# A change to a kernel

A Trainium2 kernel in Tile for eight cores. Each change is traced through the code before it is run; then its result is given, and at the end why.

## The inputs

From the reference program:

~~~python
kernel_name = 'mk_adj_resnorm_d2_adj_r2_8bfd2a'
~~~

The reference program's inputs, by name, type and shape, before any split over the cores:

~~~text
x: bfloat16 [2048, 128]
adj: bfloat16 [2048, 2048]
L0_gnn_gat_W: bfloat16 [3, 128, 128]
L0_gnn_gat_a: bfloat16 [3, 256, 1]
L0_gnn_edge_Wih: bfloat16 [384, 128]
L0_gnn_edge_Whh: bfloat16 [384, 128]
L0_gnn_edge_bih: bfloat16 [384]
L0_gnn_edge_bhh: bfloat16 [384]
L0_gnn_node_Wih: bfloat16 [384, 128]
L0_gnn_node_Whh: bfloat16 [384, 128]
L0_gnn_node_bih: bfloat16 [384]
L0_gnn_node_bhh: bfloat16 [384]
L1_gnn_W: bfloat16 [128, 128]
L1_gnn_b: bfloat16 [128]
~~~

## The kernel

This version passes the check below.

~~~python
import concourse.bass as bass
from concourse import mybir
from concourse.masks import make_identity
F32 = mybir.dt.float32
BF = mybir.dt.bfloat16
ALU = mybir.AluOpType
AF = mybir.ActivationFunctionType
AX = mybir.AxisListType
ET = mybir.EngineType
GROUPS = [list(range(8))]
BIG = 1.0e30
def input_shard_spec():
    return {"adj": (("core_a", "core_b", "hbm"), None)}
def kernel(tc, ins, outs):
    nc = tc.nc
    V, S, T, G, Y = nc.vector, nc.scalar, nc.tensor, nc.gpsimd, nc.sync
    out = outs[0][:]
    ins = {k: v[:] for k, v in ins.items()}
    adj, x = ins["adj"], ins["x"]
    with tc.sbuf_pool(name="sb", bufs=1) as P, tc.psum_pool(name="ps", bufs=1) as PS:
        def sb(name, shape, dt=F32):
            return P.tile(shape, dt, name=name)
        E = [PS.tile([128, 2, 512], F32, name="E%d" % k) for k in range(2)]
        g = PS.tile([128, 512], F32, name="g")
        def tp():
            return PS.tile([128, 1024], BF, name="tp", tag="tp", bufs=3)
        early = tc.manual_schedule(engines={ET.PE, ET.DVE, ET.Activation, ET.Pool, ET.SP})
        early.__enter__()
        zz = sb("zz", [128, 512], BF)
        V.memset(zz[:].bitcast(mybir.dt.uint32), 0)
        dumm = sb("dumm", [128, 2])
        S.activation(out=dumm[:], in_=zz[:, 0:2], func=AF.Exp)
        idb = sb("idb", [128, 128], BF)
        make_identity(nc, idb[:])
        W = sb("W", [128, 3, 128], BF)
        ar = sb("ar", [128, 128], BF)
        V.memset(ar[:].bitcast(mybir.dt.uint32), 0)
        G.dma_start(out=ar[0:6, :], in_=ins["L0_gnn_gat_a"].rearrange("h (s k) o -> (h s) (k o)", s=2))
        adj_v = adj.rearrange("(p b) j -> p b j", b=2)
        Ac = []
        x_v = x.rearrange("(r q b) c -> q r b c", q=128, b=2)
        H = sb("H", [128, 8, 2, 128], BF)
        def load_a(r0, r1):
            t = sb("A%d" % r0, [128, 2, (r1 - r0) * 256], BF)
            Ac.append((r0, r1, t))
            Y.dma_start(out=t[:], in_=adj_v[:, :, r0 * 256:r1 * 256])
        Y.dma_start(out=W[:], in_=ins["L0_gnn_gat_W"].rearrange("h c k -> c h k"))
        Y.dma_start(out=H[:, 0:4], in_=x_v[:, 0:4])
        Y.dma_start(out=H[:, 4:8], in_=x_v[:, 4:8])
        load_a(0, 1)
        load_a(1, 2)
        load_a(2, 4)
        pid_s = S.partition_id()
        dgb = sb("dgb", [128, 2], BF)
        S.dma_start(out=dgb[:], in_=adj.rearrange("r c -> (r c)")[bass.ds(pid_s * 256, 255 * 2049 + 1)][bass.ds(0, 256, step=2049)].rearrange("(p b) -> p b", b=2))
        xo = sb("xo", [128, 2, 128], BF)
        S.dma_start(out=xo[:], in_=x[bass.ds(pid_s * 256, 256), :].rearrange("(p b) c -> p b c", b=2))
        load_a(4, 6)
        load_a(6, 7)
        load_a(7, 8)
        wraw = {}
        for nm in ("edge_Wih", "edge_Whh", "node_Wih", "node_Whh"):
            wraw[nm] = sb(nm, [128, 3, 128], BF)
            Y.dma_start(out=wraw[nm][:], in_=ins["L0_gnn_" + nm].rearrange("(g p) c -> p g c", p=128))
        w1raw = sb("w1raw", [128, 128], BF)
        Y.dma_start(out=w1raw[:], in_=ins["L1_gnn_W"])
        b1b = sb("b1b", [128, 128], BF)
        Y.dma_start(out=b1b[:], in_=ins["L1_gnn_b"].partition_broadcast(128))
        ones2 = sb("ones2", [128, 128], BF)
        G.memset(ones2[:], 1.0)
        BR = {}
        for side in ("edge", "node"):
            BR[side] = sb("BR" + side, [128, 512], BF)
            G.memset(BR[side][:].bitcast(mybir.dt.uint32), 0)
            bih = ins["L0_gnn_%s_bih" % side].unsqueeze(0)
            bhh = ins["L0_gnn_%s_bhh" % side].unsqueeze(0)
            G.dma_start(out=BR[side][0:1, 0:384], in_=bih)
            G.dma_start(out=BR[side][1:2, 0:256], in_=bhh[:, 0:256])
            G.dma_start(out=BR[side][1:2, 384:512], in_=bhh[:, 256:384])
        mhalf = sb("mhalf", [128, 2])
        G.memset(mhalf[:], -0.5)
        ones_col = sb("ones_col", [128, 1], BF)
        V.memset(ones_col[:], 1.0)
        pid_v = V.partition_id()
        pid_g = G.partition_id()
        idf = sb("idf", [128, 128])
        V.tensor_copy(out=idf[:], in_=idb[:])
        SEL = sb("SEL", [128, 36], BF)
        with nc.allow_low_precision("exact 0/1"):
            V.tensor_reduce(out=SEL[:], in_=idb[:, 0:108].rearrange("p (m k) -> p m k", k=3), op=ALU.add, axis=AX.X)
        DM = sb("DM", [128, 2, 256], BF)
        V.memset(DM[:].rearrange("p b k -> p (b k)").bitcast(mybir.dt.uint32), 0)
        for b in range(2):
            V.tensor_scalar(out=DM[:, b, bass.ds(b, 128, step=2)], in0=idb[:], scalar1=2.0 * BIG, scalar2=None, op0=ALU.mult)
        def warm(n, cols=512):
            for _ in range(n):
                T.matmul(E[1][:, 1, 0:cols], zz[:, 0:128], zz[:, 0:cols], start=True, stop=True)
        warm(5)
        AT = sb("AT", [128, 16, 256], BF)
        PM = sb("PM", [128, 2, 16, 256], BF)
        GWT = sb("GWT", [128, 3, 128], BF)
        aT = sb("aT", [128, 6], BF)
        hT = sb("hT", [128, 16, 128], BF)
        WS = sb("WS", [128, 6, 3], BF)
        wr = sb("wr", [128, 6])
        u = sb("u", [128, 16, 6])
        ur = sb("ur", [128, 16, 6])
        U3 = sb("U3", [128, 16, 9, 3], BF)
        uo = sb("uo", [128, 2, 27], BF)
        cU = sb("cU", [128, 2, 18], BF)
        dg = sb("dg", [128, 2])
        dsg = sb("dsg", [128, 3, 2])
        def tr_a(r):
            t = tp()
            c0, ca = [(c[0], c[2]) for c in Ac if c[0] <= r < c[1]][0]
            for k in range(2):
                for b in range(2):
                    T.transpose(t[:, k * 256 + b * 128:k * 256 + (b + 1) * 128], ca[:, b, bass.ds((r - c0) * 256 + k, 128, step=2)], idb[:])
            dst = AT[:, 2 * r:2 * r + 2, :].rearrange("p k i -> p (k i)")
            S.copy(out=dst, in_=t[:, 0:512])
        def pm(r, n=1):
            rows = slice(2 * r, 2 * (r + n))
            V.tensor_scalar(out=PM[:, 0, rows, :], in0=AT[:, rows, :], scalar1=0.0, scalar2=None, op0=ALU.is_gt)
            (G if r == 0 else V).tensor_scalar(out=PM[:, 1, rows, :], in0=AT[:, rows, :], scalar1=0.0, scalar2=None, op0=ALU.is_lt)
        ep_ps = [E[0][:, 0, 0:18], E[0][:, 1, 0:18]]
        def mm_e(r):
            for blk in (2 * r, 2 * r + 1):
                for s in range(2):
                    for b in range(2):
                        T.matmul(ep_ps[b], PM[:, s, blk, b * 128:(b + 1) * 128], U3[:, blk].rearrange("p k s -> p (k s)")[:, s * 9:s * 9 + 18],
                                 start=(blk == 0 and s == 0), stop=(blk == 15 and s == 1))
        def tr_h(q):
            t = E[q][:, 1, :].bitcast(BF)
            for k in range(8):
                blk = q * 8 + k
                T.transpose(t[:, k * 128:(k + 1) * 128], H[:, blk // 2, blk % 2, :], idb[:])
            dst = hT[:, q * 8:q * 8 + 8, :].rearrange("p k c -> p (k c)")
            if q:
                S.copy(out=dst, in_=t)
            else:
                V.tensor_copy(out=dst, in_=t)
        def fold_a():
            t = tp()
            for h in range(3):
                T.transpose(t[:, h * 128:(h + 1) * 128], W[:, h, :], idb[:])
            t2 = tp()
            T.transpose(t2[:, 0:128], ar[:], idb[:])
            S.copy(out=GWT[:].rearrange("p h c -> p (h c)"), in_=t[:, 0:384])
            V.tensor_scalar(out=aT[:], in0=t2[:, 0:6], scalar1=-1.0, scalar2=None, op0=ALU.mult)
        def fold_a2():
            wp = PS.tile([128, 512], F32, name="wp", tag="tp", bufs=3)
            for h in range(3):
                T.matmul(wp[:, bass.ds(h, 2, step=3)], GWT[:, h, :], aT[:, 2 * h:2 * h + 2], start=True, stop=True)
            V.tensor_copy(out=WS[:, :, 0], in_=wp[:, 0:6])
            V.tensor_tensor(out=wr[:], in0=wp[:, 0:6], in1=WS[:, :, 0], op=ALU.subtract)
            V.tensor_copy(out=WS[:, :, 1], in_=wr[:])
            V.tensor_tensor(out=WS[:, :, 2], in0=wr[:], in1=WS[:, :, 1], op=ALU.subtract)
        up_ = {}
        def mm_u(q):
            if q == 0:
                up_[0] = PS.tile([128, 512], F32, name="u3p", tag="tp", bufs=3)
            for blk in range(q * 8, q * 8 + 8):
                T.matmul(up_[0][:, blk * 18:(blk + 1) * 18], hT[:, blk, :], WS[:].rearrange("p k s -> p (k s)"), start=True, stop=True)
        def u_a():
            V.tensor_reduce(out=u[:], in_=up_[0][:, 0:288].rearrange("p (t k s) -> p t k s", t=16, s=3), op=ALU.add, axis=AX.X)
        def u_split():
            yield V.tensor_copy(out=U3[:, :, 0:6, 0], in_=u[:])
            yield V.tensor_tensor(out=ur[:], in0=u[:], in1=U3[:, :, 0:6, 0], op=ALU.subtract)
            yield V.tensor_copy(out=U3[:, :, 0:6, 1], in_=ur[:])
            yield V.tensor_tensor(out=U3[:, :, 0:6, 2], in0=ur[:], in1=U3[:, :, 0:6, 1], op=ALU.subtract)
            yield V.tensor_copy(out=U3[:, :, 6:9, :].rearrange("p t k s -> p t (k s)"), in_=U3[:, :, 0:3, :].rearrange("p t k s -> p t (k s)"))
        def diag():
            G.tensor_copy(out=dg[:], in_=dgb[:])
            G.tensor_scalar(out=dsg[:, 0, :], in0=dg[:], scalar1=0.0, scalar2=-1.0, op0=ALU.is_gt, op1=ALU.mult)
            G.tensor_scalar(out=dsg[:, 1, :], in0=dg[:], scalar1=0.0, scalar2=-1.0, op0=ALU.is_lt, op1=ALU.mult)
        cV = sb("cV", [128, 2, 18], BF)
        def own():
            G.tensor_copy(out=uo[:], in_=U3[:, bass.ds(pid_g * 2, 2)].rearrange("p t k s -> p t (k s)"))
            for b in range(2):
                G.tensor_scalar(out=cU[:, b], in0=uo[:, b, 0:18], scalar1=dsg[:, 0, b:b + 1], scalar2=None, op0=ALU.mult)
                G.tensor_scalar(out=cV[:, b], in0=uo[:, b, 9:27], scalar1=dsg[:, 1, b:b + 1], scalar2=None, op0=ALU.mult)
        warm(3, 256)
        fold_a()
        tr_h(0)
        fold_a2()
        tr_h(1)
        tr_a(0)
        mm_u(0)
        mm_u(1)
        u_a()
        tr_a(1)
        pm(0)
        us = u_split()
        next(us)
        diag()
        tr_a(2)
        pm(1)
        next(us)
        tr_a(3)
        next(us)
        pm(2, 2)
        next(us)
        next(us)
        own()
        tr_a(4)
        tr_a(5)
        pm(4, 2)
        mm_e(0)
        tr_a(6)
        mm_e(1)
        tr_a(7)
        mm_e(2)
        mm_e(3)
        pm(6)
        mm_e(4)
        mm_e(5)
        for c in (cU, cV):
            for b in range(2):
                T.matmul(ep_ps[b], idb[:], c[:, b], start=False, stop=False)
        mm_e(6)
        pm(7)
        mm_e(7)
        PAY1 = sb("PAY1", [128, 2, 6, 3], BF)
        EC = sb("EC", [128, 8, 36], BF)
        ep = sb("ep", [128, 2, 6])
        le = sb("le", [128, 2, 6])
        lr = sb("lr", [128, 2, 6])
        V.tensor_reduce(out=ep[:], in_=E[0][:, :, 0:18].rearrange("p b (k s) -> p b k s", s=3), op=ALU.add, axis=AX.X)
        V.scalar_tensor_tensor(out=le[:], in0=ep[:], scalar=0.2, in1=ep[:], op0=ALU.mult, op1=ALU.min)
        V.tensor_copy(out=PAY1[:, :, :, 0], in_=le[:])
        V.tensor_tensor(out=PAY1[:, :, :, 1], in0=le[:], in1=PAY1[:, :, :, 0], op=ALU.subtract)
        V.tensor_tensor(out=lr[:], in0=le[:], in1=PAY1[:, :, :, 0], op=ALU.subtract)
        V.tensor_tensor(out=PAY1[:, :, :, 2], in0=lr[:], in1=PAY1[:, :, :, 1], op=ALU.subtract)
        with tc.collective(replica_groups=GROUPS, shared_outs=[EC[:]], sems=1) as cc:
            inc = cc.remote_dma_broadcast_einops(EC[:], PAY1[:].rearrange("p b k s -> p (b k s)"),
                                                 remote_sem=cc.sems[0], repeat="R p f -> S p R f")
            cc.wait_inc(cc.sems[0], inc, acquire=[EC[:]])
        WT = {nm: sb(nm + "T", [128, 384], BF) for nm in wraw}
        xoT = sb("xoT", [128, 2, 128], BF)
        W1T = sb("W1T", [128, 128], BF)
        w1c = sb("w1c", [128, 128], BF)
        w1m = sb("w1m", [128, 1])
        NB = sb("NB", [128, 2, 2048], BF)
        corr = sb("corr", [128, 2, 128], BF)
        dh = sb("dh", [128, 2, 2])
        hd = sb("hd", [128, 2, 128])
        for r0, r1, ca in Ac:
            V.tensor_scalar(out=NB[:, :, r0 * 256:r1 * 256], in0=ca[:], scalar1=0.0, scalar2=BIG, op0=ALU.is_le, op1=ALU.mult)
        for b in range(2):
            V.tensor_tensor(out=NB[:, b, bass.ds(pid_v * 256, 256)], in0=NB[:, b, bass.ds(pid_v * 256, 256)], in1=DM[:, b, :], op=ALU.add)
        G.tensor_scalar(out=dsg[:, 2, :], in0=dg[:], scalar1=-1.0, scalar2=None, op0=ALU.mult)
        for b in range(2):
            G.tensor_scalar(out=corr[:, b, :], in0=idb[:], scalar1=dsg[:, 2, b:b + 1], scalar2=None, op0=ALU.mult)
        G.tensor_scalar(out=dh[:, 0, :], in0=dg[:], scalar1=-0.5, scalar2=None, op0=ALU.mult)
        G.tensor_scalar(out=dh[:, 1, :], in0=dg[:], scalar1=0.5, scalar2=None, op0=ALU.mult)
        for b in range(2):
            G.tensor_scalar(out=hd[:, b, :], in0=xo[:, b, :], scalar1=dh[:, 1, b:b + 1], scalar2=None, op0=ALU.mult)
        nsT = sb("nsT", [128, 2, 128], BF)
        te = sb("te", [128, 2, 256])
        gen = sb("gen", [128, 2, 256])
        def edge_weights():
            for nm in ("edge_Wih", "edge_Whh"):
                t = tp()
                for k in range(3):
                    T.transpose(t[:, k * 128:(k + 1) * 128], wraw[nm][:, k, :], idb[:])
                if nm == "edge_Wih":
                    for b in range(2):
                        T.transpose(t[:, 384 + b * 128:512 + b * 128], xo[:, b, :], idb[:])
                    S.copy(out=xoT[:].rearrange("p b i -> p (b i)"), in_=t[:, 384:640])
                S.copy(out=WT[nm][:], in_=t[:, 0:384])
        def node_support():
            np_ = PS.tile([128, 512], F32, name="np_", tag="tp", bufs=3)
            ns = np_[:, 0:256]
            for blk in range(16):
                T.matmul(ns, H[:, blk // 2, blk % 2, :], AT[:, blk, :], start=(blk == 0), stop=False)
            for b in range(2):
                T.matmul(ns[:, b * 128:(b + 1) * 128], xo[:, b, :], corr[:, b, :], start=False, stop=(b == 1))
            S.copy(out=nsT[:].rearrange("p b i -> p (b i)"), in_=ns)
        def edge_gates(b):
            ge = PS.tile([128, 512], F32, name="ge", tag="tp", bufs=3)
            T.matmul(ge[:], ones2[:], BR["edge"][:], start=True, stop=False, skip_group_check=True)
            T.matmul(ge[:, 0:256], xoT[:, b, :], WT["edge_Whh"][:, 0:256], start=False, stop=False, skip_group_check=True)
            T.matmul(ge[:, 384:512], xoT[:, b, :], WT["edge_Whh"][:, 256:384], start=False, stop=False, skip_group_check=True)
            T.matmul(ge[:, 0:384], nsT[:, b, :], WT["edge_Wih"][:], start=False, stop=True, skip_group_check=True)
            S.activation(out=te[:, b], in_=ge[:, 0:256], func=AF.Tanh, scale=0.5)
            S.copy(out=gen[:, b], in_=ge[:, 256:512])
        edge_weights()
        node_support()
        warm(3)
        ETr = sb("ETr", [128, 3, 128], BF)
        ECf = EC[:].rearrange("p r k -> p (r k)")
        tE = tp()
        groups = ((0, 6), (6, 12), (12, 16))
        for k, (b0, b1) in enumerate(groups):
            T.transpose(tE[0:(b1 - b0) * 18, k * 128:(k + 1) * 128], ECf[:, b0 * 18:b1 * 18], idb[:])
        S.copy(out=ETr[0:108, 0:2].rearrange("p k i -> p (k i)"), in_=tE[0:108, 0:256])
        S.copy(out=ETr[0:72, 2], in_=tE[0:72, 256:384])
        def ebc(h, hf):
            for blk in range(hf * 8, hf * 8 + 8):
                k, m = blk // 6, blk % 6
                rows = 72 if k == 2 else 108
                T.matmul(E[hf][:, blk // 4 % 2, bass.ds((blk // 2 % 2) * 256 + blk % 2, 128, step=2)],
                         SEL[0:rows, m * 6 + h:m * 6 + h + 1].to_broadcast([rows, 128]), ETr[0:rows, k, :], start=True, stop=True, skip_group_check=True)
        mn = sb("mn", [128, 6])
        den = sb("den", [128, 6])
        rs = sb("rs", [128, 6])
        ME, AE, L, tt = {}, {}, {}, {}
        mh = sb("mh", [128, 6])
        def ttr(k, hf):
            if hf == 0:
                L[k] = P.tile([128, 2048], F32, name="L", tag="L", bufs=3)
            V.tensor_tensor_reduce(out=L[k][:, hf * 1024:(hf + 1) * 1024], in0=E[hf][:].rearrange("p k f -> p (k f)"),
                                   in1=NB[:, k % 2, hf * 1024:(hf + 1) * 1024], op0=ALU.add, op1=ALU.min, scale=1.0,
                                   scalar=mh[:, k:k + 1] if hf else 3.0e38, accum_out=(mn if hf else mh)[:, k:k + 1])
        den2 = sb("den2", [128, 2])
        def exp_(k, halves=False):
            ME[k] = P.tile([128, 2048], BF, name="ME", tag="ME", bufs=3)
            AE[k] = P.tile([128, 16, 128], BF, name="AE", tag="AE", bufs=4)
            if halves:
                for hf in range(2):
                    S.activation(out=ME[k][:, hf * 1024:(hf + 1) * 1024], in_=L[k][:, hf * 1024:(hf + 1) * 1024], func=AF.Exp, scale=-1.0,
                                 bias=mn[:, k:k + 1], accum_out=den2[:, hf:hf + 1])
            else:
                S.activation(out=ME[k][:], in_=L[k][:], func=AF.Exp, scale=-1.0, bias=mn[:, k:k + 1], accum_out=den[:, k:k + 1])
        def tr(k, hf):
            tt[k, hf] = t = tp()
            for m in range(8):
                blk = hf * 8 + m
                T.transpose(t[:, m * 128:(m + 1) * 128], ME[k][:, bass.ds((blk // 2) * 256 + blk % 2, 128, step=2)], idb[:])
        def mul_v(k, hf):
            V.tensor_tensor(out=AE[k][:, hf * 8:hf * 8 + 8, :], in0=tt[k, hf][:].rearrange("p (m i) -> p m i", i=128),
                            in1=AT[:, hf * 8:hf * 8 + 8, (k % 2) * 128:(k % 2 + 1) * 128], op=ALU.mult)
        MT = {}
        def cp(k, hf):
            MT[k, hf] = t = P.tile([128, 8, 128], BF, name="MT", tag="MT", bufs=4)
            S.copy(out=t[:].rearrange("p m i -> p (m i)"), in_=tt[k, hf][:])
        def mul_p(k, hf):
            G.tensor_tensor(out=AE[k][:, hf * 8:hf * 8 + 8, :], in0=MT[k, hf][:],
                            in1=AT[:, hf * 8:hf * 8 + 8, (k % 2) * 128:(k % 2 + 1) * 128], op=ALU.mult)
        Gn = sb("Gn", [128, 3, 256], BF)
        def gcol(k):
            c = (k // 2) % 2 * 256 + (k % 2) * 128
            return g[:, c:c + 128]
        def gmm(k, hf):
            for m in range(8):
                blk = hf * 8 + m
                T.matmul(gcol(k), H[:, blk // 2, blk % 2, :], AE[k][:, blk, :], start=False, stop=True, skip_group_check=True)
        def rsb_v(k):
            V.reciprocal(out=rs[:, k:k + 1], in_=den[:, k:k + 1])
        RB = {}
        def rsb(k):
            o = PS.tile([128, 512], F32, name="rbp", tag="tp", bufs=3)
            T.transpose(o[:, 0:128], rs[:, k:k + 1].to_broadcast([128, 128]), idf[:])
            RB[k] = t = P.tile([128, 128], F32, name="RB", tag="RB", bufs=6)
            S.copy(out=t[:], in_=o[:, 0:128])
        def gn_(k):
            o = gcol(k)
            V.tensor_tensor(out=Gn[:, k // 2, (k % 2) * 128:(k % 2 + 1) * 128], in0=o, in1=RB[k][:], op=ALU.mult)
        def edge_pool():
            ue = sb("ue", [128, 2, 128])
            ue2 = sb("ue2", [128, 2, 128])
            G.tensor_tensor(out=ue[:], in0=te[:, :, 0:128], in1=gen[:, :, 128:256], op=ALU.mult)
            G.tensor_tensor(out=ue[:], in0=ue[:], in1=gen[:, :, 128:256], op=ALU.add)
            G.tensor_tensor(out=ue2[:], in0=gen[:, :, 0:128], in1=gen[:, :, 0:128], op=ALU.add)
            G.tensor_tensor(out=ue[:], in0=ue[:], in1=ue2[:], op=ALU.add)
            return ue
        Y0 = sb("Y0", [128, 2, 128])
        ne = sb("ne", [128, 2, 128])
        VW = sb("VW", [128, 3, 384], BF)
        sc = sb("sc", [128, 2])
        r1 = sb("r1", [128, 2])
        req = sb("req", [128, 2])
        sbb = sb("sbb", [128, 2, 128])
        def weights_a():
            t = tp()
            for k in range(3):
                T.transpose(t[:, k * 128:(k + 1) * 128], wraw["node_Wih"][:, k, :], idb[:])
                T.transpose(t[:, 384 + k * 128:512 + k * 128], wraw["node_Whh"][:, k, :], idb[:])
            S.copy(out=WT["node_Wih"][:], in_=t[:, 0:384])
            S.copy(out=WT["node_Whh"][:], in_=t[:, 384:768])
        def weights_b():
            t = tp()
            T.transpose(t[:, 0:128], w1c[:], idb[:])
            V.tensor_copy(out=W1T[:], in_=t[:, 0:128])
        def vmm(h):
            vp = PS.tile([128, 512], F32, name="vp", tag="tp", bufs=3)
            T.matmul(vp[:, 0:384], GWT[:, h, :], WT["node_Wih"][:], start=True, stop=True)
            S.activation(out=VW[:, h, :], in_=vp[:, 0:384], func=AF.Copy, scale=1.0 / 3.0)
        def rowsum():
            vp = PS.tile([128, 512], F32, name="rp", tag="tp", bufs=3)
            for b in range(2):
                for blk in range(16):
                    T.matmul(vp[:, b:b + 1], AT[:, blk, b * 128:(b + 1) * 128], ones_col[:], start=(blk == 0), stop=(blk == 15))
            V.tensor_scalar(out=r1[:], in0=vp[:, 0:2], scalar1=1.0, scalar2=None, op0=ALU.add)
            V.tensor_scalar(out=req[:], in0=r1[:], scalar1=0.0, scalar2=None, op0=ALU.is_equal)
            V.tensor_tensor(out=r1[:], in0=r1[:], in1=req[:], op=ALU.add)
            G.tensor_tensor(out=sc[:], in0=r1[:], in1=mhalf[:], op=ALU.pow)
            V.tensor_scalar(out=req[:], in0=req[:], scalar1=-1.0, scalar2=1.0, op0=ALU.mult, op1=ALU.add)
            G.tensor_tensor(out=sc[:], in0=sc[:], in1=req[:], op=ALU.mult)
            for b in range(2):
                G.tensor_scalar(out=sbb[:, b, :], in0=b1b[:], scalar1=sc[:, b:b + 1], scalar2=None, op0=ALU.mult)
        def w1_center():
            V.tensor_reduce(out=w1m[:], in_=w1raw[:], op=ALU.add, axis=AX.X)
            V.tensor_scalar(out=w1m[:], in0=w1m[:], scalar1=-1.0 / 128, scalar2=None, op0=ALU.mult)
            V.tensor_scalar(out=w1c[:], in0=w1raw[:], scalar1=w1m[:], scalar2=None, op0=ALU.add)
        w_ = sb("w_", [128, 2, 128])
        w2_ = sb("w2_", [128, 2, 128])
        def edge_close():
            V.scalar_tensor_tensor(out=w_[:], in0=w_[:], scalar=0.5, in1=ne[:], op0=ALU.mult, op1=ALU.add)
            for b in range(2):
                V.scalar_tensor_tensor(out=Y0[:, b, :], in0=w_[:, b, :], scalar=dg[:, b:b + 1], in1=xo[:, b, :], op0=ALU.mult, op1=ALU.add)
        def edge_pool2():
            G.tensor_tensor(out=w_[:], in0=xo[:], in1=ne[:], op=ALU.subtract)
            G.tensor_tensor(out=w2_[:], in0=te[:, :, 128:256], in1=w_[:], op=ALU.mult)
            G.tensor_tensor(out=w_[:], in0=w_[:], in1=w2_[:], op=ALU.add)
        ebc(0, 0)
        ebc(0, 1)
        T.matmul(g[:], zz[:, 0:128], zz[:], start=True, stop=True, skip_group_check=True)
        early.__exit__(None, None, None)
        tc.no_sync_barrier()
        ttr(0, 0)
        ttr(0, 1)
        ttr(1, 0)
        ttr(1, 1)
        for b in range(2):
            edge_gates(b)
        ebc(1, 0)
        exp_(0)
        tr(0, 0)
        ebc(1, 1)
        tr(0, 1)
        ttr(2, 0)
        ttr(2, 1)
        rowsum()
        mul_v(0, 0)
        mul_v(0, 1)
        w1_center()
        exp_(1)
        tr(1, 0)
        cp(1, 0)
        tr(1, 1)
        cp(1, 1)
        mul_p(1, 0)
        mul_p(1, 1)
        gmm(0, 0)
        gmm(0, 1)
        ttr(3, 0)
        ttr(3, 1)
        ebc(2, 0)
        exp_(2)
        ebc(2, 1)
        ttr(4, 0)
        ttr(4, 1)
        ue = edge_pool()
        tr(2, 0)
        tr(2, 1)
        mul_v(2, 0)
        mul_v(2, 1)
        exp_(3)
        weights_a()
        weights_b()
        gmm(2, 0)
        gmm(2, 1)
        tr(3, 0)
        tr(3, 1)
        ttr(5, 0)
        ttr(5, 1)
        mul_v(3, 0)
        mul_v(3, 1)
        exp_(4)
        S.activation(out=ne[:], in_=ue[:], func=AF.Tanh, scale=0.5)
        edge_pool2()
        tr(4, 0)
        tr(4, 1)
        gmm(1, 0)
        gmm(1, 1)
        gmm(3, 0)
        gmm(3, 1)
        for k in range(4):
            rsb_v(k)
            rsb(k)
        for k in range(4):
            gn_(k)
        V.memset(g[:, 0:256], 0.0)
        exp_(5, True)
        mul_v(4, 0)
        mul_v(4, 1)
        for h in range(3):
            vmm(h)
        gmm(4, 0)
        gmm(4, 1)
        rsb_v(4)
        rsb(4)
        tr(5, 0)
        mul_v(5, 0)
        gn_(4)
        tr(5, 1)
        mul_v(5, 1)
        V.tensor_tensor(out=den[:, 5:6], in0=den2[:, 0:1], in1=den2[:, 1:2], op=ALU.add)
        rsb_v(5)
        rsb(5)
        gmm(5, 0)
        gmm(5, 1)
        edge_close()
        tn = sb("tn", [128, 2, 256])
        un = sb("un", [128, 2, 128])
        nn = sb("nn", [128, 2, 128])
        qn = sb("qn", [128, 2, 128])
        y = sb("y", [128, 2, 128])
        yT = sb("yT", [128, 2, 128], BF)
        PAY2 = sb("PAY2", [128, 2, 128], BF)
        YA = sb("YA", [128, 8, 256], BF)
        x1 = sb("x1", [128, 2, 128])
        PAY3 = sb("PAY3", [128, 2, 128], BF)
        OA = sb("OA", [128, 8, 256], BF)
        rsc = sb("rsc", [128, 2])
        def stats(src, nm):
            bs = sb(nm + "bs", [128, 2, 6])
            mv = sb(nm + "mv", [128, 2, 2])
            ve = sb(nm + "ve", [128, 2])
            def one(b):
                V.bn_stats(out=bs[:, b, :], in_=src[:, b, :])
                V.bn_aggr(out=mv[:, b, :], in_=bs[:, b, :])
                V.tensor_scalar(out=ve[:, b:b + 1], in0=mv[:, b, 1:2], scalar1=1e-5, scalar2=None, op0=ALU.add)
                G.tensor_tensor(out=ve[:, b:b + 1], in0=ve[:, b:b + 1], in1=mhalf[:, 0:1], op=ALU.pow)
            return mv, ve, one
        mv, rstd, st1 = stats(y, "l1")
        def gates(b):
            gnp = E[b][:, 0, :]
            T.matmul(gnp, ones2[:], BR["node"][:], start=True, stop=False, skip_group_check=True)
            T.matmul(gnp[:, 0:256], xoT[:, b, :], WT["node_Whh"][:, 0:256], start=False, stop=False, skip_group_check=True)
            T.matmul(gnp[:, 384:512], xoT[:, b, :], WT["node_Whh"][:, 256:384], start=False, stop=False, skip_group_check=True)
        def gates2(b, hs):
            for h in hs:
                T.matmul(E[b][:, 0, 0:384], Gn[:, h, b * 128:(b + 1) * 128], VW[:, h, :], start=False, stop=(h == 2), skip_group_check=True)
        def cell1(b):
            gnp = E[b][:, 0, :]
            S.activation(out=tn[:, b], in_=gnp[:, 0:256], func=AF.Tanh, scale=0.5)
            V.scalar_tensor_tensor(out=un[:, b], in0=tn[:, b, 0:128], scalar=1.0, in1=gnp[:, 384:512], op0=ALU.add, op1=ALU.mult)
            V.scalar_tensor_tensor(out=un[:, b], in0=un[:, b], scalar=0.5, in1=gnp[:, 256:384], op0=ALU.mult, op1=ALU.add)
            S.activation(out=nn[:, b], in_=un[:, b], func=AF.Tanh)
            V.tensor_scalar(out=qn[:, b, :], in0=tn[:, b, 128:256], scalar1=dh[:, 0, b:b + 1], scalar2=dh[:, 1, b:b + 1], op0=ALU.mult, op1=ALU.add)
            V.scalar_tensor_tensor(out=hd[:, b], in0=tn[:, b, 128:256], scalar=1.0, in1=hd[:, b], op0=ALU.add, op1=ALU.mult)
            V.tensor_tensor(out=Y0[:, b], in0=Y0[:, b], in1=hd[:, b], op=ALU.add)
        hp = {}
        def cell2(b):
            V.tensor_tensor(out=y[:, b], in0=nn[:, b], in1=qn[:, b], op=ALU.mult)
            V.tensor_tensor(out=y[:, b], in0=y[:, b], in1=Y0[:, b], op=ALU.add)
            st1(b)
            t = PS.tile([128, 512], F32, name="yt", tag="tp", bufs=3)
            T.transpose(t[:, 0:128], y[:, b], idf[:])
            S.copy(out=yT[:, b], in_=t[:, 0:128])
            hp[b] = PS.tile([128, 512], F32, name="hp", tag="tp", bufs=3)
            T.matmul(hp[b][:, 0:128], yT[:, b], W1T[:], start=True, stop=True)
        def cell3(b):
            V.tensor_tensor(out=rsc[:, b:b + 1], in0=rstd[:, b:b + 1], in1=sc[:, b:b + 1], op=ALU.mult)
            V.scalar_tensor_tensor(out=PAY2[:, b, :], in0=hp[b][:, 0:128], scalar=rsc[:, b:b + 1], in1=sbb[:, b, :], op0=ALU.mult, op1=ALU.add)
        for b in range(2):
            gates(b)
        gates2(0, (0, 1, 2))
        gates2(1, (0, 1))
        gn_(5)
        gates2(1, (2,))
        cell1(0)
        cell1(1)
        cell2(0)
        cell2(1)
        cell3(0)
        cell3(1)
        with tc.collective(replica_groups=GROUPS, shared_outs=[YA[:]], sems=1) as cc:
            inc = cc.remote_dma_broadcast_einops(YA[:], PAY2[:].rearrange("p b c -> p (b c)"), remote_sem=cc.sems[0], repeat="R p f -> S p R f")
            cc.wait_inc(cc.sems[0], inc, acquire=[YA[:]])
        for b in range(2):
            V.tensor_scalar(out=x1[:, b, :], in0=y[:, b, :], scalar1=mv[:, b, 0:1], scalar2=rstd[:, b:b + 1], op0=ALU.subtract, op1=ALU.mult)
        y2 = sb("y2", [128, 2, 128])
        mv2, rstd2, st2 = stats(y2, "l2")
        for b in range(2):
            T.matmul(E[b][:, 1, 0:128], idb[:], PAY2[:, b, :], start=True, stop=False)
        for b in range(2):
            for blk in range(16):
                T.matmul(E[b][:, 1, 0:128], AT[:, blk, b * 128:(b + 1) * 128], YA[:, blk // 2, (blk % 2) * 128:(blk % 2 + 1) * 128], start=False, stop=(blk == 15))
            V.scalar_tensor_tensor(out=y2[:, b, :], in0=E[b][:, 1, 0:128], scalar=sc[:, b:b + 1], in1=x1[:, b, :], op0=ALU.mult, op1=ALU.add)
            st2(b)
        for b in range(2):
            V.tensor_scalar(out=PAY3[:, b, :], in0=y2[:, b, :], scalar1=mv2[:, b, 0:1], scalar2=rstd2[:, b:b + 1], op0=ALU.subtract, op1=ALU.mult)
        with tc.collective(replica_groups=GROUPS, shared_outs=[OA[:]], sems=1) as cc:
            inc = cc.remote_dma_broadcast_einops(OA[:], PAY3[:].rearrange("p b c -> p (b c)"), remote_sem=cc.sems[0], repeat="R p f -> S p R f")
            cc.wait_inc(cc.sems[0], inc, acquire=[OA[:]])
        out_v = out.rearrange("(r p b) c -> p r b c", r=8, b=2)
        OAv = OA[:].rearrange("p r (b c) -> p r b c", b=2)
        Y.dma_start(out=out_v[:, 0:4], in_=OAv[:, 0:4])
        S.dma_start(out=out_v[:, 4:8], in_=OAv[:, 4:8])
~~~

## The check

Each version is built for the chip and then run in the instruction-level simulator with its race detector on. The run must end, and the outputs must be finite and agree with the reference within bounds. A version can fail by a data race, a semaphore race, a deadlock, NaN or inf, wrong values, a read of memory that it has not written, or a refusal by the build. The simulator fills memory that was never written with NaN and refuses most reads of bytes that still belong to an earlier tile. Tile gives a tile its slot at its first write; tiles of one tag take their slots in the order in which the code first writes them, while other ready work may be reordered; a deadlock over slots is found when the kernel is built.

## Change 1, to the kernel above

~~~diff
--- before.py
+++ after.py
@@ -117,7 +117,10 @@
                 for b in range(2):
                     T.transpose(t[:, k * 256 + b * 128:k * 256 + (b + 1) * 128], ca[:, b, bass.ds((r - c0) * 256 + k, 128, step=2)], idb[:])
             dst = AT[:, 2 * r:2 * r + 2, :].rearrange("p k i -> p (k i)")
-            S.copy(out=dst, in_=t[:, 0:512])
+            if r == 0:
+                V.tensor_copy(out=dst, in_=t[:, 0:512])
+            else:
+                S.copy(out=dst, in_=t[:, 0:512])
         def pm(r, n=1):
             rows = slice(2 * r, 2 * (r + n))
             V.tensor_scalar(out=PM[:, 0, rows, :], in0=AT[:, rows, :], scalar1=0.0, scalar2=None, op0=ALU.is_gt)
@@ -144,9 +147,10 @@
             for h in range(3):
                 T.transpose(t[:, h * 128:(h + 1) * 128], W[:, h, :], idb[:])
             t2 = tp()
+            S.copy(out=GWT[:].rearrange("p h c -> p (h c)"), in_=t[:, 0:384])
+            tr_h(0)
             T.transpose(t2[:, 0:128], ar[:], idb[:])
-            S.copy(out=GWT[:].rearrange("p h c -> p (h c)"), in_=t[:, 0:384])
-            V.tensor_scalar(out=aT[:], in0=t2[:, 0:6], scalar1=-1.0, scalar2=None, op0=ALU.mult)
+            S.activation(out=aT[:], in_=t2[:, 0:6], func=AF.Copy, scale=-1.0)
         def fold_a2():
             wp = PS.tile([128, 512], F32, name="wp", tag="tp", bufs=3)
             for h in range(3):
@@ -176,12 +180,18 @@
         cV = sb("cV", [128, 2, 18], BF)
         def own():
             G.tensor_copy(out=uo[:], in_=U3[:, bass.ds(pid_g * 2, 2)].rearrange("p t k s -> p t (k s)"))
-            for b in range(2):
-                G.tensor_scalar(out=cU[:, b], in0=uo[:, b, 0:18], scalar1=dsg[:, 0, b:b + 1], scalar2=None, op0=ALU.mult)
-                G.tensor_scalar(out=cV[:, b], in0=uo[:, b, 9:27], scalar1=dsg[:, 1, b:b + 1], scalar2=None, op0=ALU.mult)
+            for c, k in ((cU, 0), (cV, 1)):
+                G.tensor_tensor(out=c[:], in0=uo[:, :, 9 * k:9 * k + 18], in1=dsg[:, k, :].unsqueeze(2).to_broadcast([128, 2, 18]), op=ALU.mult)
+        corr = sb("corr", [128, 2, 128], BF)
+        dh = sb("dh", [128, 2, 2])
+        def diag2():
+            G.tensor_scalar(out=dsg[:, 2, :], in0=dg[:], scalar1=-1.0, scalar2=None, op0=ALU.mult)
+            for b in range(2):
+                G.tensor_scalar(out=corr[:, b, :], in0=idb[:], scalar1=dsg[:, 2, b:b + 1], scalar2=None, op0=ALU.mult)
+            G.tensor_scalar(out=dh[:, 0, :], in0=dg[:], scalar1=-0.5, scalar2=None, op0=ALU.mult)
+            G.tensor_scalar(out=dh[:, 1, :], in0=dg[:], scalar1=0.5, scalar2=None, op0=ALU.mult)
         warm(3, 256)
         fold_a()
-        tr_h(0)
         fold_a2()
         tr_h(1)
         tr_a(0)
@@ -202,13 +212,14 @@
         next(us)
         next(us)
         own()
+        diag2()
         tr_a(4)
         tr_a(5)
         pm(4, 2)
+        tr_a(6)
+        tr_a(7)
         mm_e(0)
-        tr_a(6)
         mm_e(1)
-        tr_a(7)
         mm_e(2)
         mm_e(3)
         pm(6)
@@ -241,20 +252,10 @@
         w1c = sb("w1c", [128, 128], BF)
         w1m = sb("w1m", [128, 1])
         NB = sb("NB", [128, 2, 2048], BF)
-        corr = sb("corr", [128, 2, 128], BF)
-        dh = sb("dh", [128, 2, 2])
-        hd = sb("hd", [128, 2, 128])
         for r0, r1, ca in Ac:
             V.tensor_scalar(out=NB[:, :, r0 * 256:r1 * 256], in0=ca[:], scalar1=0.0, scalar2=BIG, op0=ALU.is_le, op1=ALU.mult)
         for b in range(2):
             V.tensor_tensor(out=NB[:, b, bass.ds(pid_v * 256, 256)], in0=NB[:, b, bass.ds(pid_v * 256, 256)], in1=DM[:, b, :], op=ALU.add)
-        G.tensor_scalar(out=dsg[:, 2, :], in0=dg[:], scalar1=-1.0, scalar2=None, op0=ALU.mult)
-        for b in range(2):
-            G.tensor_scalar(out=corr[:, b, :], in0=idb[:], scalar1=dsg[:, 2, b:b + 1], scalar2=None, op0=ALU.mult)
-        G.tensor_scalar(out=dh[:, 0, :], in0=dg[:], scalar1=-0.5, scalar2=None, op0=ALU.mult)
-        G.tensor_scalar(out=dh[:, 1, :], in0=dg[:], scalar1=0.5, scalar2=None, op0=ALU.mult)
-        for b in range(2):
-            G.tensor_scalar(out=hd[:, b, :], in0=xo[:, b, :], scalar1=dh[:, 1, b:b + 1], scalar2=None, op0=ALU.mult)
         nsT = sb("nsT", [128, 2, 128], BF)
         te = sb("te", [128, 2, 256])
         gen = sb("gen", [128, 2, 256])
@@ -386,11 +387,14 @@
             vp = PS.tile([128, 512], F32, name="vp", tag="tp", bufs=3)
             T.matmul(vp[:, 0:384], GWT[:, h, :], WT["node_Wih"][:], start=True, stop=True)
             S.activation(out=VW[:, h, :], in_=vp[:, 0:384], func=AF.Copy, scale=1.0 / 3.0)
-        def rowsum():
-            vp = PS.tile([128, 512], F32, name="rp", tag="tp", bufs=3)
+        rp_ = {}
+        def rowsum_mm():
+            rp_[0] = vp = PS.tile([128, 512], F32, name="rp", tag="tp", bufs=3)
             for b in range(2):
                 for blk in range(16):
                     T.matmul(vp[:, b:b + 1], AT[:, blk, b * 128:(b + 1) * 128], ones_col[:], start=(blk == 0), stop=(blk == 15))
+        def rowsum():
+            vp = rp_[0]
             V.tensor_scalar(out=r1[:], in0=vp[:, 0:2], scalar1=1.0, scalar2=None, op0=ALU.add)
             V.tensor_scalar(out=req[:], in0=r1[:], scalar1=0.0, scalar2=None, op0=ALU.is_equal)
             V.tensor_tensor(out=r1[:], in0=r1[:], in1=req[:], op=ALU.add)
@@ -407,6 +411,7 @@
         w2_ = sb("w2_", [128, 2, 128])
         def edge_close():
             V.scalar_tensor_tensor(out=w_[:], in0=w_[:], scalar=0.5, in1=ne[:], op0=ALU.mult, op1=ALU.add)
+            G.tensor_tensor(out=w_[:], in0=w_[:], in1=xo[:], op=ALU.add)
             for b in range(2):
                 V.scalar_tensor_tensor(out=Y0[:, b, :], in0=w_[:, b, :], scalar=dg[:, b:b + 1], in1=xo[:, b, :], op0=ALU.mult, op1=ALU.add)
         def edge_pool2():
@@ -416,92 +421,94 @@
         ebc(0, 0)
         ebc(0, 1)
         T.matmul(g[:], zz[:, 0:128], zz[:], start=True, stop=True, skip_group_check=True)
-        early.__exit__(None, None, None)
-        tc.no_sync_barrier()
         ttr(0, 0)
+        ttr(1, 0)
         ttr(0, 1)
-        ttr(1, 0)
         ttr(1, 1)
         for b in range(2):
             edge_gates(b)
+        ue = edge_pool()
+        rowsum_mm()
         ebc(1, 0)
+        weights_a()
         exp_(0)
+        ebc(1, 1)
         tr(0, 0)
-        ebc(1, 1)
+        rowsum()
+        ttr(2, 0)
+        ttr(3, 0)
+        w1_center()
         tr(0, 1)
-        ttr(2, 0)
+        S.activation(out=ne[:], in_=ue[:], func=AF.Tanh, scale=0.5)
+        exp_(1)
+        mul_v(0, 0)
         ttr(2, 1)
-        rowsum()
-        mul_v(0, 0)
-        mul_v(0, 1)
-        w1_center()
-        exp_(1)
+        ebc(2, 0)
+        edge_pool2()
         tr(1, 0)
         cp(1, 0)
+        mul_v(0, 1)
+        mul_p(1, 0)
+        ttr(3, 1)
+        exp_(2)
         tr(1, 1)
-        cp(1, 1)
-        mul_p(1, 0)
-        mul_p(1, 1)
         gmm(0, 0)
         gmm(0, 1)
-        ttr(3, 0)
-        ttr(3, 1)
-        ebc(2, 0)
-        exp_(2)
         ebc(2, 1)
+        cp(1, 1)
+        mul_p(1, 1)
         ttr(4, 0)
         ttr(4, 1)
-        ue = edge_pool()
+        exp_(3)
         tr(2, 0)
         tr(2, 1)
         mul_v(2, 0)
         mul_v(2, 1)
-        exp_(3)
-        weights_a()
         weights_b()
         gmm(2, 0)
         gmm(2, 1)
+        ttr(5, 0)
+        ttr(5, 1)
+        exp_(4)
+        gmm(1, 0)
+        gmm(1, 1)
         tr(3, 0)
         tr(3, 1)
-        ttr(5, 0)
-        ttr(5, 1)
         mul_v(3, 0)
         mul_v(3, 1)
-        exp_(4)
-        S.activation(out=ne[:], in_=ue[:], func=AF.Tanh, scale=0.5)
-        edge_pool2()
+        edge_close()
+        for h in range(3):
+            vmm(h)
         tr(4, 0)
         tr(4, 1)
-        gmm(1, 0)
-        gmm(1, 1)
+        exp_(5, True)
         gmm(3, 0)
         gmm(3, 1)
         for k in range(4):
             rsb_v(k)
-            rsb(k)
-        for k in range(4):
-            gn_(k)
-        V.memset(g[:, 0:256], 0.0)
-        exp_(5, True)
         mul_v(4, 0)
         mul_v(4, 1)
-        for h in range(3):
-            vmm(h)
+        rsb(0)
+        rsb(1)
+        gn_(0)
+        gn_(1)
+        V.memset(g[:, 0:256], 0.0)
+        tr(5, 0)
         gmm(4, 0)
         gmm(4, 1)
+        rsb(2)
+        rsb(3)
         rsb_v(4)
         rsb(4)
-        tr(5, 0)
         mul_v(5, 0)
+        gn_(2)
         gn_(4)
         tr(5, 1)
         mul_v(5, 1)
         V.tensor_tensor(out=den[:, 5:6], in0=den2[:, 0:1], in1=den2[:, 1:2], op=ALU.add)
         rsb_v(5)
+        gn_(3)
         rsb(5)
-        gmm(5, 0)
-        gmm(5, 1)
-        edge_close()
         tn = sb("tn", [128, 2, 256])
         un = sb("un", [128, 2, 128])
         nn = sb("nn", [128, 2, 128])
@@ -509,10 +516,8 @@
         y = sb("y", [128, 2, 128])
         yT = sb("yT", [128, 2, 128], BF)
         PAY2 = sb("PAY2", [128, 2, 128], BF)
-        YA = sb("YA", [128, 8, 256], BF)
         x1 = sb("x1", [128, 2, 128])
         PAY3 = sb("PAY3", [128, 2, 128], BF)
-        OA = sb("OA", [128, 8, 256], BF)
         rsc = sb("rsc", [128, 2])
         def stats(src, nm):
             bs = sb(nm + "bs", [128, 2, 6])
@@ -521,8 +526,7 @@
             def one(b):
                 V.bn_stats(out=bs[:, b, :], in_=src[:, b, :])
                 V.bn_aggr(out=mv[:, b, :], in_=bs[:, b, :])
-                V.tensor_scalar(out=ve[:, b:b + 1], in0=mv[:, b, 1:2], scalar1=1e-5, scalar2=None, op0=ALU.add)
-                G.tensor_tensor(out=ve[:, b:b + 1], in0=ve[:, b:b + 1], in1=mhalf[:, 0:1], op=ALU.pow)
+                G.tensor_scalar(out=ve[:, b:b + 1], in0=mv[:, b, 1:2], scalar1=1e-5, scalar2=-0.5, op0=ALU.add, op1=ALU.pow)
             return mv, ve, one
         mv, rstd, st1 = stats(y, "l1")
         def gates(b):
@@ -538,12 +542,11 @@
             S.activation(out=tn[:, b], in_=gnp[:, 0:256], func=AF.Tanh, scale=0.5)
             V.scalar_tensor_tensor(out=un[:, b], in0=tn[:, b, 0:128], scalar=1.0, in1=gnp[:, 384:512], op0=ALU.add, op1=ALU.mult)
             V.scalar_tensor_tensor(out=un[:, b], in0=un[:, b], scalar=0.5, in1=gnp[:, 256:384], op0=ALU.mult, op1=ALU.add)
+            S.activation(out=qn[:, b, :], in_=tn[:, b, 128:256], func=AF.Identity, scale=dh[:, 0, b:b + 1], bias=dh[:, 1, b:b + 1])
             S.activation(out=nn[:, b], in_=un[:, b], func=AF.Tanh)
-            V.tensor_scalar(out=qn[:, b, :], in0=tn[:, b, 128:256], scalar1=dh[:, 0, b:b + 1], scalar2=dh[:, 1, b:b + 1], op0=ALU.mult, op1=ALU.add)
-            V.scalar_tensor_tensor(out=hd[:, b], in0=tn[:, b, 128:256], scalar=1.0, in1=hd[:, b], op0=ALU.add, op1=ALU.mult)
-            V.tensor_tensor(out=Y0[:, b], in0=Y0[:, b], in1=hd[:, b], op=ALU.add)
         hp = {}
         def cell2(b):
+            V.tensor_tensor(out=nn[:, b], in0=nn[:, b], in1=xo[:, b], op=ALU.subtract)
             V.tensor_tensor(out=y[:, b], in0=nn[:, b], in1=qn[:, b], op=ALU.mult)
             V.tensor_tensor(out=y[:, b], in0=y[:, b], in1=Y0[:, b], op=ALU.add)
             st1(b)
@@ -555,38 +558,56 @@
         def cell3(b):
             V.tensor_tensor(out=rsc[:, b:b + 1], in0=rstd[:, b:b + 1], in1=sc[:, b:b + 1], op=ALU.mult)
             V.scalar_tensor_tensor(out=PAY2[:, b, :], in0=hp[b][:, 0:128], scalar=rsc[:, b:b + 1], in1=sbb[:, b, :], op0=ALU.mult, op1=ALU.add)
-        for b in range(2):
-            gates(b)
+        YB = [sb("YB%d" % b, [128, 8, 128], BF) for b in range(2)]
+        gates(0)
         gates2(0, (0, 1, 2))
+        cell1(0)
+        gmm(5, 0)
+        gmm(5, 1)
+        gates(1)
         gates2(1, (0, 1))
         gn_(5)
         gates2(1, (2,))
-        cell1(0)
+        cell2(0)
         cell1(1)
-        cell2(0)
-        cell2(1)
-        cell3(0)
-        cell3(1)
-        with tc.collective(replica_groups=GROUPS, shared_outs=[YA[:]], sems=1) as cc:
-            inc = cc.remote_dma_broadcast_einops(YA[:], PAY2[:].rearrange("p b c -> p (b c)"), remote_sem=cc.sems[0], repeat="R p f -> S p R f")
-            cc.wait_inc(cc.sems[0], inc, acquire=[YA[:]])
-        for b in range(2):
-            V.tensor_scalar(out=x1[:, b, :], in0=y[:, b, :], scalar1=mv[:, b, 0:1], scalar2=rstd[:, b:b + 1], op0=ALU.subtract, op1=ALU.mult)
+        with tc.collective(replica_groups=GROUPS, shared_outs=[YB[0][:], YB[1][:]], sems=2) as cc:
+            cell3(0)
+            inc0 = cc.remote_dma_broadcast_einops(YB[0][:], PAY2[:, 0, :], remote_sem=cc.sems[0], repeat="R p f -> S p R f")
+            cell2(1)
+            cell3(1)
+            inc1 = cc.remote_dma_broadcast_einops(YB[1][:], PAY2[:, 1, :], remote_sem=cc.sems[1], repeat="R p f -> S p R f")
+            for b in range(2):
+                V.tensor_scalar(out=x1[:, b, :], in0=y[:, b, :], scalar1=mv[:, b, 0:1], scalar2=rstd[:, b:b + 1], op0=ALU.subtract, op1=ALU.mult)
+            warm(5)
+            cc.wait_inc(cc.sems[0], inc0, acquire=[YB[0][:]])
+            cc.wait_inc(cc.sems[1], inc1, acquire=[YB[1][:]])
         y2 = sb("y2", [128, 2, 128])
         mv2, rstd2, st2 = stats(y2, "l2")
+        OB = [sb("OB%d" % b, [128, 8, 128], BF) for b in range(2)]
+        o_ = [E[b][:, 0, 0:128] for b in range(2)]
+        def agg(b, bp):
+            for r in range(8):
+                T.matmul(o_[b], AT[:, 2 * r + bp, b * 128:(b + 1) * 128], YB[bp][:, r, :], start=False, stop=(bp == 1 and r == 7))
+        def fin1(b):
+            V.scalar_tensor_tensor(out=y2[:, b, :], in0=o_[b], scalar=sc[:, b:b + 1], in1=x1[:, b, :], op0=ALU.mult, op1=ALU.add)
+            st2(b)
+        def fin2(b):
+            V.tensor_scalar(out=PAY3[:, b, :], in0=y2[:, b, :], scalar1=mv2[:, b, 0:1], scalar2=rstd2[:, b:b + 1], op0=ALU.subtract, op1=ALU.mult)
         for b in range(2):
-            T.matmul(E[b][:, 1, 0:128], idb[:], PAY2[:, b, :], start=True, stop=False)
+            T.matmul(o_[b], idb[:], PAY2[:, b, :], start=True, stop=False)
+        for bp in range(2):
+            for b in range(2):
+                agg(b, bp)
+        fin1(0)
+        fin1(1)
+        with tc.collective(replica_groups=GROUPS, shared_outs=[OB[0][:], OB[1][:]], sems=2) as cc:
+            fin2(0)
+            inc0 = cc.remote_dma_broadcast_einops(OB[0][:], PAY3[:, 0, :], remote_sem=cc.sems[0], repeat="R p f -> S p R f")
+            fin2(1)
+            inc1 = cc.remote_dma_broadcast_einops(OB[1][:], PAY3[:, 1, :], remote_sem=cc.sems[1], repeat="R p f -> S p R f")
+            cc.wait_inc(cc.sems[0], inc0, acquire=[OB[0][:]])
+            cc.wait_inc(cc.sems[1], inc1, acquire=[OB[1][:]])
+        out_v = out.rearrange("(r p b) c -> p r b c", r=8, b=2)
         for b in range(2):
-            for blk in range(16):
-                T.matmul(E[b][:, 1, 0:128], AT[:, blk, b * 128:(b + 1) * 128], YA[:, blk // 2, (blk % 2) * 128:(blk % 2 + 1) * 128], start=False, stop=(blk == 15))
-            V.scalar_tensor_tensor(out=y2[:, b, :], in0=E[b][:, 1, 0:128], scalar=sc[:, b:b + 1], in1=x1[:, b, :], op0=ALU.mult, op1=ALU.add)
-            st2(b)
-        for b in range(2):
-            V.tensor_scalar(out=PAY3[:, b, :], in0=y2[:, b, :], scalar1=mv2[:, b, 0:1], scalar2=rstd2[:, b:b + 1], op0=ALU.subtract, op1=ALU.mult)
-        with tc.collective(replica_groups=GROUPS, shared_outs=[OA[:]], sems=1) as cc:
-            inc = cc.remote_dma_broadcast_einops(OA[:], PAY3[:].rearrange("p b c -> p (b c)"), remote_sem=cc.sems[0], repeat="R p f -> S p R f")
-            cc.wait_inc(cc.sems[0], inc, acquire=[OA[:]])
-        out_v = out.rearrange("(r p b) c -> p r b c", r=8, b=2)
-        OAv = OA[:].rearrange("p r (b c) -> p r b c", b=2)
-        Y.dma_start(out=out_v[:, 0:4], in_=OAv[:, 0:4])
-        S.dma_start(out=out_v[:, 4:8], in_=OAv[:, 4:8])
+            (Y, S)[b].dma_start(out=out_v[:, :, b], in_=OB[b][:])
+        early.__exit__(None, None, None)
~~~

### Trace

1. Hunks in order.
 - `tr_a`: block 0 evacuated by DVE instead of ACT (tag `tp`, `AT`).
 - `fold_a`: `GWT` copied earlier, `tr_h(0)` moved inside (`E[0]` bank 1), `aT` by ACT.
 - `own`: two broadcast products on Pool; new `diag2` takes over `corr` and `dh`; `hd` goes.
 - `tr_a(6)`, `tr_a(7)` precede `mm_e(0)`.
 - `rowsum` split into `rowsum_mm` and the rest (`tp`).
 - `edge_close`: Pool adds `xo` to `w_`.
 - Main sequence reordered (`L`, `ME`, `AE`, `MT`, `tp`, `g`, `E`); barrier gone, manual schedule lasts to the end.
 - `stats`: one Pool op with `pow`; `cell1`/`cell2`: new algebra, `qn` on ACT.
 - Two collectives each with two semaphores, `YB`, `OB`, compute inside, `warm(5)`; aggregation in `E[b]` bank 0; output per `b`.

2. Early part. Is anything used before it exists? `tr_h` is defined above `fold_a`. `t` is written by three transposes and read by the `GWT` copy; `t2` is first written after `tr_h(0)`, so the first-write order is still t, t2, wp. `aT` takes PSUM to SBUF on ACT with scale -1.0, legal and exact. `AT` rows 0:2 are written by DVE before `pm(0)` reads them. `tr_h(0)` fills `E[0]` bank 1 and is evacuated before `mm_e(0)` opens its groups there. Closed.

3. `own`: `uo` is [128,2,27]. For k=0 the slice is 0:18, for k=1 it is 9:27, both [128,2,18]; `dsg[:, k, :]` becomes [128,2,1] broadcast to 18. The values equal the former per-b products, and all operands are SBUF, as Pool requires. `diag2` reads `dg` from `diag()`, and `corr` is written before `node_support`. No remaining line names `hd`, `YA` or `OA`.

4. Is the algebra the same? Before: y = nn·dg(1−z) + dg·z·xo + dg·e + xo, where e is `w_` after its first line. Now `Y0` = dg(e + xo) + xo and y = (nn − xo)·dg(1−z) + Y0. The xo terms: −dg(1−z) + dg = dg·z, plus xo. Identical. `qn` on ACT is scale·in + bias with `dh[:,0]` = −dg/2 and `dh[:,1]` = dg/2, the former product. `edge_close` runs after `edge_pool2` has written `w_`; its writers and readers are ordered by Tile.

5. E hazards. `ebc(1,0)` overwrites `E[0]` after `ttr(0,0)` and `ttr(1,0)`; `ebc(1,1)` follows `ttr(0,1)`, `ttr(1,1)`. `ebc(2,0)` comes after `ttr(2,0)` and `ttr(3,0)`; `ebc(2,1)` after `ttr(3,1)`. `gates(0)` follows `ttr(5,0)`. No score is overwritten before both b have read it. `mh` column k is written at hf 0 and read at hf 1, distinct per k.

6. Slots of L, ME, AE. `L[3]` is the fourth of three: it needs `exp_(0)`, written earlier; `L[4]` needs `exp_(1)`, `L[5]` needs `exp_(2)`, both earlier. `ME[3]` needs `tr(0,*)`, `ME[4]` `tr(1,*)`, `ME[5]` `tr(2,*)`, all earlier. AE first writes go 0,1,2,3,4,5; AE4 needs `gmm(0,*)`, AE5 `gmm(2,*)`, earlier too.

7. `tp`, three slots, first-write order: ge0, ge1, rp, wa, tr00, tr01, tr10, tr11, tr20, tr21, wb, tr30, tr31, vp0, vp1, vp2, tr40, tr41, rsb0, rsb1, tr50, rsb2, rsb3, rsb4, tr51, rsb5. tr01 after rp: `rowsum()` reads rp on DVE and is coded before `tr(0,1)`. tr11 after tr00: `mul_v(0,0)` precedes. vp1, vp2 after tr30, tr31: `mul_v(3,*)` precede. rsb1 after tr40: `mul_v(4,0)` precedes.
 rsb4 stands three after tr50, whose reader `mul_v(5,0)` is coded after `rsb(4)`. Does this close a cycle? PE would wait for DVE's `mul_v(5,0)`; DVE before it has `rsb_v(4)`, the memset and `gn_(0)`, `gn_(1)`, none waiting on rsb4; the tile tr50 and AE5's slot come from earlier PE work. ACT's copies for rsb2 and rsb3 are earlier. Even under strict rotation DVE advances and frees the slot, and from a free pool rsb2's slot would serve. No cycle.

8. Cross-engine order on in-order queues. ACT runs exp_0, the `ne` tanh, exp_1; the tanh waits for Pool's `edge_pool`, which waits only for `te` and `gen`. Pool then does the rowsum tail, `edge_pool2`, `mul_p(1,0)`, waiting on earlier DVE and ACT work. PE's `ebc(2,0)` before `tr(1,0)` waits for DVE's `ttr(3,0)`, which waits for `exp_(0)`. Every wait points to earlier code except the one of step 7.

9. Bank g. Columns: k=0 and 4 use 0:128, 1 and 5 use 128:256, 2 at 256, 3 at 384. `gn_(0)`, `gn_(1)` read, then 0:256 is set to 0, then `gmm(4)` adds. The Trainium skill's PSUM page says VectorE writes leave the written-bits alone and a matmul without the flag adds where a bit is set; the `zz` matmul set all 512 columns, so adding to 0 is right. `gn_(2)` and `gn_(3)` read late, but nothing touches 256:512 after `gmm(3)`. The bank is shared with `gmm(4)` and `gmm(5)`; Tile serializes same-bank accesses of two engines.

10. Gates. `gates2(0,(0,1,2))` needs `gn_(0)`, `gn_(2)`, `gn_(4)`, all coded; `gates2(1,(0,1))` needs `gn_(1)` and `gn_(3)`; `gn_(5)` follows `gmm(5)` and precedes `gates2(1,(2,))`. `RB[5]` is from `rsb(5)`. `VW` is written by `vmm` after `weights_a` filled `WT`.

11. `stats`: `mv[:, b, 1:2]` + 1e-5, then power −0.5 with an immediate on Pool, SBUF both ways; `pow` already ran there as `tensor_tensor`. The Trainium skill does not say which immediate ops Pool has; some doubt remains.

12. Second collective. `cell3(0)` writes `PAY2[:,0]`, then its broadcast; `cell2(1)`, `cell3(1)` write `PAY2[:,1]` and their own tiles. hp0 is read before yt1 and hp1 take slots. Each broadcast has its own semaphore and wait, so neither wait can be met by the other's increments. `x1` reads `y`, `mv`, `rstd` of both b, all written. `warm(5)` writes `E[1]` bank 1, whose last reader was `ttr(5,1)`. How the collective treats compute inside it is not visible in the printed lines.

13. Aggregation. `o_[b]` starts with `idb` times `PAY2`, after `cell1(b)` has read that bank. The two groups lie in different banks, so interleaving cannot clear each other's bits. bp=0, r=0: `AT` block 0 with `YB[0][:,0]`; bp=1, r=7: block 15 with `YB[1][:,7]`, stop. This matches blk = 2r+bp of before. Output row = 256r + 2p + b from `OB[b][:, r]`, right.

14. Space: `YB` and `OB` total what `YA` and `OA` did; `hd` frees 1 KiB. PSUM stays 4+1+3 banks.

15. Weighing: no fault found. The riskiest new access is rsb4's slot, closed because `mul_v(5,0)` on DVE depends on nothing after `rsb(4)`. Residual doubt lies with compute inside the collectives under the extended manual schedule. The forecast is a pass.

Verdict before the run: it passes the check (chance of passing: 82 in 100).

### Result

The version was refused by the build.

~~~text
AssertionError: tensor_scalar on nc.gpsimd: op0=add and op1=pow must each be one of bypass, add, subtract, mult, max, min, is_equal, is_gt, is_ge, is_le, is_lt, the Pool engine's TENSOR_SCALAR op set (neuron-cc: NCC_IXCG966 "Instruction engine check failed (Pool)"; a bit-vector op pair is a Vector-engine-only form there, NCC_IBIR766). not_equal and the bit-vector ops run on nc.vector.tensor_scalar; divide, pow, mod and abs_max on neither engine's tensor_scalar
~~~

## Trying a fix

The build refuses a `tensor_scalar` on `nc.gpsimd` with op0=add and op1=pow: Pool's op set there includes add but not pow. Change 1 brings this in with the one `G.tensor_scalar` line inside `one(b)` of `stats`. It is called as `st1` and `st2`, so both layer norms use it. Step 11 took the older `pow` as support, but that was a `G.tensor_tensor` against `mhalf`. According to the message, moving the pair to VectorE would not help, since pow runs in neither engine's `tensor_scalar`. The repair has to supply (variance + 1e-5) to the power -0.5. Two Pool instructions do so: a `tensor_scalar` with add alone, then `tensor_tensor` with `mhalf[:, 0:1]`. That keeps the work off VectorE, as the change intended. The other printed `G.tensor_scalar` calls use only mult, is_gt and is_lt, all of them listed.

~~~diff
--- before.py
+++ after.py
@@ -527,5 +527,6 @@
                 V.bn_stats(out=bs[:, b, :], in_=src[:, b, :])
                 V.bn_aggr(out=mv[:, b, :], in_=bs[:, b, :])
-                G.tensor_scalar(out=ve[:, b:b + 1], in0=mv[:, b, 1:2], scalar1=1e-5, scalar2=-0.5, op0=ALU.add, op1=ALU.pow)
+                G.tensor_scalar(out=ve[:, b:b + 1], in0=mv[:, b, 1:2], scalar1=1e-5, scalar2=None, op0=ALU.add)
+                G.tensor_tensor(out=ve[:, b:b + 1], in0=ve[:, b:b + 1], in1=mhalf[:, 0:1], op=ALU.pow)
             return mv, ve, one
         mv, rstd, st1 = stats(y, "l1")
~~~

Add is in Pool's listed set, and `tensor_tensor` with pow against `mhalf` passed in the earlier kernel. Both instructions use SBUF and the same partitions, and no tile is added, so space is unchanged. The refusal came while the code was being traced, so a later fault may still be hidden: compute inside the two collectives, the manual schedule now reaching the end, or a slot deadlock. The recount of slots and queues found none, so a pass is expected. Chance of passing: 80 in 100.

The patched version passed the check.

The run confirms that the split form builds and that, with it, the rest of the change passes in the simulator; the patched version was not run on a chip. The patch cures the fault for the check: the refused pair is gone and the formula stays. It gives up the single fused Pool instruction, and both instructions stay on Pool. The one edit serves `st1` and `st2`; the code shows no other place to mend.

## Why change 1 failed

The rule that decides the case comes from the build's assertion: on Pool, each op of a `tensor_scalar` is tested against that instruction's own set. `stats(y, "l1")` itself only makes tiles; the refused line is issued when `one` runs, first through `st1(0)` inside `cell2(0)`.

Before the change, `V.tensor_scalar` did only the add, and the power went through `G.tensor_tensor` with the tile that `G.memset(mhalf[:], -0.5)` fills. `rowsum` still takes its power for `sc` that way.

On a chip. The build refuses this version, so no program exists and nothing reaches a chip.

The trace in hindsight. Step 11 went wrong. It stood on the faulty line and eased the doubt with "`pow` already ran there as `tensor_tensor`". That carries the legality of an op from one instruction to another without a check. Step 15 then dropped the doubt: its "no fault found" is false, and it ranked rsb4's slot above this op.

The printed code gave a warning. In the starting kernel `pow` appears only in `tensor_tensor`, never with an immediate.

Step 12 left doubt about compute inside the collective. `cc.wait_inc` as used there itself holds no engine; later accesses to the acquired `YB` buffers wait for the counts. The patched version keeps that code, the slot order of step 7 and the extended schedule, so the other doubts of the trace did not decide the case.

To carry over. When a change writes a new `tensor_scalar` on Pool, moves one there or gives one another op, as here by fusing the add with the power of a Pool `tensor_tensor`, check each of `op0` and `op1` against the op set of that instruction on that engine. An op accepted in `tensor_tensor`, here `pow`, may be refused in `tensor_scalar`.
